# A change to a kernel

A Trainium2 kernel in Tile for eight cores. Each change is traced through the code before it is run; then its result is given, and at the end why.

## The reference

~~~python
import numpy as np
import jax
import jax.numpy as jnp
def _softmax(x, axis=-1):
    return jax.nn.softmax(x, axis=axis)
def _gelu(x):
    return jax.nn.gelu(x, approximate=True)
def _silu(x):
    return jax.nn.silu(x)
def _sigmoid(x):
    return jax.nn.sigmoid(x)
def _layernorm(x, axis=-1, eps=1e-05):
    m = jnp.mean(x, axis=axis, keepdims=True)
    v = jnp.var(x, axis=axis, keepdims=True)
    return (x - m) / jnp.sqrt(v + eps)
def _scatter_add(tgt, idx, src, axis=0):
    return tgt.at[idx].add(src)
def _segment_sum(src, seg, n):
    return jax.ops.segment_sum(src, seg, n)
kernel_name = 'mk_prb_d1_jaxref_r2_11a9bf'
def setup_float32(seed: int=0):
    np.random.seed(seed)
    _w = jnp.asarray
    def _L0_attn_setup():
        import jax, jax.numpy as jnp
        import numpy as np
        B, S, E = (2, 1024, 512)
        H, W_SIZE = (16, 128)
        D = E // H
        key = jax.random.key(0)
        ks = jax.random.split(key, 7)
        std = 1.0 / np.sqrt(E)
        return {'x': jax.random.normal(ks[0], (B, S, E), dtype=jnp.float32), 'Wq': jax.random.normal(ks[1], (E, E), dtype=jnp.float32) * std, 'bq': jax.random.normal(ks[2], (E,), dtype=jnp.float32) * std, 'Wk': jax.random.normal(ks[3], (E, E), dtype=jnp.float32) * std, 'bk': jax.random.normal(ks[4], (E,), dtype=jnp.float32) * std, 'Wv': jax.random.normal(ks[5], (E, E), dtype=jnp.float32) * std, 'bv': jax.random.normal(ks[6], (E,), dtype=jnp.float32) * std}
    _L0_attn_in = _L0_attn_setup()
    def _L0_ffn_setup():
        import math
        import jax, jax.numpy as jnp
        import numpy as np
        CAPACITY_FACTOR = 1.25
        key = jax.random.key(0)
        ks = jax.random.split(key, 5)
        B, S, H, F, E = (4, 2048, 512, 512, 32)
        scale_in = 1.0 / math.sqrt(H)
        scale_mid = 1.0 / math.sqrt(F)
        return {'x': jax.random.normal(ks[0], (B, S, H), dtype=jnp.float32), 'w_router': jax.random.normal(ks[1], (H, E), dtype=jnp.float32) * scale_in, 'w_gate': jax.random.normal(ks[2], (E, H, F), dtype=jnp.float32) * scale_in, 'w_up': jax.random.normal(ks[3], (E, H, F), dtype=jnp.float32) * scale_in, 'w_down': jax.random.normal(ks[4], (E, F, H), dtype=jnp.float32) * scale_mid}
    _L0_ffn_in = _L0_ffn_setup()
    _d = {'L0_attn_x': _L0_attn_in['x'], 'L0_attn_Wq': _L0_attn_in['Wq'], 'L0_attn_bq': _L0_attn_in['bq'], 'L0_attn_Wk': _L0_attn_in['Wk'], 'L0_attn_bk': _L0_attn_in['bk'], 'L0_attn_Wv': _L0_attn_in['Wv'], 'L0_attn_bv': _L0_attn_in['bv'], 'L0_ffn_w_router': _L0_ffn_in['w_router'], 'L0_ffn_w_gate': _L0_ffn_in['w_gate'], 'L0_ffn_w_up': _L0_ffn_in['w_up'], 'L0_ffn_w_down': _L0_ffn_in['w_down']}
    _x0 = _d['L0_attn_x']
    _d['L0_attn_x'] = jax.random.normal(jax.random.fold_in(jax.random.key(0), 1), (8, 1024, 512), dtype=_x0.dtype)
    del _x0
    return _d
def reference_float32(L0_attn_x, L0_attn_Wq, L0_attn_bq, L0_attn_Wk, L0_attn_bk, L0_attn_Wv, L0_attn_bv, L0_ffn_w_router, L0_ffn_w_gate, L0_ffn_w_up, L0_ffn_w_down):
    def _L0_attn_ref(x, Wq, bq, Wk, bk, Wv, bv):
        import jax, jax.numpy as jnp
        import numpy as np
        B, S, E = (2, 1024, 512)
        H, W_SIZE = (16, 128)
        D = E // H
        b, s, e = x.shape
        scale = jnp.float32(D) ** (-0.5)
        q = (x @ Wq.T + bq).reshape(b, H, s, D)
        k = (x @ Wk.T + bk).reshape(b, H, s, D)
        v = (x @ Wv.T + bv).reshape(b, H, s, D)
        i = jnp.arange(s)[:, None]
        j = jnp.arange(s)[None, :]
        mask = (j >= i - W_SIZE) & (j < i + W_SIZE)
        qk = jnp.einsum('bhid,bhjd->bhij', q, k)
        scores = jnp.where(mask, qk, 0.0) * scale
        probs = jax.nn.softmax(scores, axis=-1)
        out = jnp.einsum('bhij,bhjd->bhid', probs, v)
        out = out.transpose(0, 2, 1, 3).reshape(b, s, e)
        return out
    def _L0_ffn_ref(x, w_router, w_gate, w_up, w_down):
        import math
        import jax, jax.numpy as jnp
        import numpy as np
        CAPACITY_FACTOR = 1.25
        B, S, H = x.shape
        E = w_gate.shape[0]
        T = B * S
        C = int(math.ceil(CAPACITY_FACTOR * T / E))
        xt = x.reshape(T, H)
        logits = xt @ w_router
        probs = jax.nn.softmax(logits, axis=-1)
        top1 = jnp.argmax(probs, axis=-1)
        gate = jnp.take_along_axis(probs, top1[:, None], axis=1)[:, 0]
        onehot = jax.nn.one_hot(top1, E, dtype=jnp.int32)
        pos = jnp.cumsum(onehot, axis=0)[jnp.arange(T), top1] - 1
        accepted = pos < C
        slot = jnp.where(accepted, top1 * C + pos, E * C)
        buf = jnp.zeros((E * C + 1, H), dtype=x.dtype).at[slot].set(xt)
        buf = buf[:E * C].reshape(E, C, H)
        g = jnp.einsum('ech,ehf->ecf', buf, w_gate)
        u = jnp.einsum('ech,ehf->ecf', buf, w_up)
        y = jnp.einsum('ecf,efh->ech', jax.nn.silu(g) * u, w_down)
        out_tok = y.reshape(E * C, H)[jnp.clip(slot, 0, E * C - 1)]
        out_tok = jnp.where(accepted[:, None], out_tok * gate[:, None], 0.0)
        return (xt + out_tok).reshape(B, S, H)
    x = L0_attn_x
    xn = _layernorm(x, axis=-1)
    x = x + _L0_attn_ref(xn, L0_attn_Wq, L0_attn_bq, L0_attn_Wk, L0_attn_bk, L0_attn_Wv, L0_attn_bv) + _L0_ffn_ref(xn, L0_ffn_w_router, L0_ffn_w_gate, L0_ffn_w_up, L0_ffn_w_down)
    return x
_drawn_inputs = setup_float32
def setup_float32(seed=0):
    import zlib
    import numpy as np
    out = dict(_drawn_inputs(seed))
    spreads = {}
    factors = {'L0_attn_Wq': 2.833, 'L0_attn_bq': 8.0, 'L0_attn_bk': 8.0, 'L0_attn_bv': 8.0}
    for name, (base, spread) in spreads.items():
        noise = np.random.default_rng([zlib.crc32(name.encode()), seed]).standard_normal(out[name].shape)
        drawn = base * np.exp(spread * noise) if base else spread * noise
        out[name] = jnp.asarray(drawn.astype(out[name].dtype))
    for name, factor in factors.items():
        out[name] = (out[name] * factor).astype(out[name].dtype)
    return out
def setup_inputs():
    return {k: jnp.asarray(v).astype(jnp.bfloat16) for k, v in setup_float32(0).items()}
def reference(**inputs):
    out = reference_float32(**{k: v.astype(jnp.float32) for k, v in inputs.items()})
    return jax.tree.map(lambda v: v.astype(jnp.bfloat16), out)
~~~

## The kernel

This version passes the check below. Parts that the changes do not touch are left out, as marked.

~~~python
from contextlib import ExitStack
import concourse.bass as bass
import concourse.tile as tile
from concourse import mybir
from concourse.kernels.custom_comms.operand import get_peer_info
from concourse.libnrt import ArmIdentity
from concourse.masks import make_identity
BF = mybir.dt.bfloat16
F32 = mybir.dt.float32
I32 = mybir.dt.int32
U32 = mybir.dt.uint32
ALU = mybir.AluOpType
ACTF = mybir.ActivationFunctionType
AX = mybir.AxisListType
P = 128
NB = 8
E = 512
H = 16
D = 32
NE = 32
EL = 4
C = 320
CR = 321
G8 = [list(range(8))]
SCALE = float(D) ** -0.5
CORES = {}
# ... lines 27 to 29 left out
def input_shard_spec():
    shard = ("core_a", "core_b", "hbm")
    return {
        "L0_ffn_w_gate": (shard, None, None),
        "L0_ffn_w_up": (shard, None, None),
        "L0_ffn_w_down": (shard, None, None),
    }
def kernel(tc, ins, outs):
# ... lines 38 to 45 left out
    with ctx:
        const = ctx.enter_context(tc.tile_pool(name="const", bufs=1))
        big = ctx.enter_context(tc.tile_pool(name="big", bufs=1))
        work = ctx.enter_context(tc.tile_pool(name="work", bufs=2))
        ppool = ctx.enter_context(tc.tile_pool(name="pp", bufs=4))
        spsum = ctx.enter_context(tc.tile_pool(name="sps", bufs=2, space=bass.MemoryType.PSUM))
        mpsum = ctx.enter_context(tc.tile_pool(name="mps", bufs=4, space=bass.MemoryType.PSUM))
        def mm_tile(shape, dt=F32):
            return mpsum.tile(shape, dt, name="mm", tag="mm")
        man = ctx.enter_context(tc.manual_schedule(engines={mybir.EngineType.PE, mybir.EngineType.Activation,
                                                            mybir.EngineType.DVE, mybir.EngineType.Pool}))
        wr = const.tile([P, 4, NE], BF, name="wr")
        nc.scalar.dma_start(out=wr[:], in_=ins["L0_ffn_w_router"][:, :].rearrange("(t p) e -> p t e", p=P))
        xs = big.tile([P, NB, E], BF, name="xs")
# ... lines 60 to 64 left out
        wall = ppool.tile([P, 3, 4, E], BF, name="wall", tag="pt")
        for m, n in enumerate(("Wq", "Wk", "Wv")):
            nc.sync.dma_start(out=wall[:, m], in_=ins["L0_attn_" + n][:, :].rearrange("(t p) k -> p t k", p=P))
        braw = const.tile([16, 3, D], BF, name="braw")
        for m, n in enumerate(("bq", "bk", "bv")):
            nc.sync.dma_start(out=braw[:, m, :], in_=ins["L0_attn_" + n][:].rearrange("(c d) -> c d", d=D))
        arena = big.tile([P, 34816], BF, name="arena")
        wexp = arena[:, 0:24576].rearrange("p (e m t f) -> p e m t f", e=EL, m=3, t=4)
        xg = arena[:, 24576:29696].rearrange("p (g f) -> p g f", g=10)
        xgT = arena[:, 29696:34816].rearrange("p (t s) -> p t s", t=4)
# ... lines 75 to 81 left out
        def load_experts(which, behind):
            for el, k in which:
                n = ("w_gate", "w_up", "w_down")[k]
                d = nc.sync.dma_start(out=wexp[:, el, k], in_=ins["L0_ffn_" + n][el, :, :].rearrange("(t p) f -> p t f", p=P))
                if behind is None:
                    continue
                tc.add_manual_dep(d.ins, behind.ins.name, mybir.DependencyInfo(mybir.DependencyClass.Sync, mybir.DependencyReason.DATA),
                                  reason="leave the queues to more urgent transfers")
        load_experts([(0, 0), (0, 1)], None)
        ident = const.tile([P, P], BF, name="ident")
        make_identity(nc, ident[:])
        ones = const.tile([P, P], BF, name="ones")
        nc.vector.memset(ones[:], 1.0)
        warm = const.tile([P, 1], F32, name="warm")
        nc.vector.memset(warm[:], 0.0)
        nc.scalar.activation(out=warm[:], in_=warm[:], func=ACTF.Exp)
        desc32 = const.tile([P, NE], F32, name="desc32")
        nc.gpsimd.iota(desc32[:], pattern=[[-1, NE]], base=NE, channel_multiplier=0, allow_small_or_imprecise_dtypes=True)
        i8 = const.tile([P, 8], F32, name="i8")
        nc.gpsimd.iota(i8[:], pattern=[[1, 8]], base=0, channel_multiplier=0, allow_small_or_imprecise_dtypes=True)
        mhalf = const.tile([P, NB], F32, name="mhalf")
        nc.gpsimd.memset(mhalf[:], -0.5)
        tri = const.tile([P, P], BF, name="tri")
        nc.gpsimd.affine_select(out=tri[:], in_=ones[:], pattern=[[1, P]], compare_op=ALU.is_gt, fill=0.0,
                                base=0, channel_multiplier=-1)
        iotap = const.tile([P, 1], F32, name="iotap")
        nc.gpsimd.iota(iotap[:], pattern=[[0, 1]], base=0, channel_multiplier=1, allow_small_or_imprecise_dtypes=True)
        nc.gpsimd.iota(lo_ref, pattern=[[1, 64], [0, 64]], base=0, channel_multiplier=0, allow_small_or_imprecise_dtypes=True)
        descb = const.tile([P, NE], BF, name="descb")
        nc.vector.tensor_copy(descb[:], desc32[:])
        identf = const.tile([P, P], F32, name="identf")
        nc.vector.tensor_copy(identf[:], ident[:])
        myc = const.tile([P, EL], F32, name="myc")
        nc.vector.tensor_copy(myc[:], desc32[:, bass.ds(pid_v * EL, EL)])
        slot0 = const.tile([P, 1], F32, name="slot0")
        nc.vector.tensor_scalar(out=slot0[:], in0=myc[:, 0:1], scalar1=512.0, scalar2=None, op0=ALU.mult)
        before = const.tile([P, 8], F32, name="before")
        nc.vector.tensor_copy(before[:, 0:1], i8[:, bass.ds(pid_v, 1)])
        nc.vector.tensor_scalar(out=before[:], in0=i8[:], scalar1=before[:, 0:1], scalar2=None, op0=ALU.is_lt)
        for _ in range(7):
            idle = mm_tile([P, 4, P])
            nc.tensor.matmul(idle[:], lhsT=ones[:], rhs=ones[:].unsqueeze(1).to_broadcast([P, 4, P]), start=True, stop=True)
        csum = mm_tile([P, NE])
        for kt in range(4):
            nc.tensor.matmul(csum[:], lhsT=ones[:], rhs=wr[:, kt, :], start=(kt == 0), stop=(kt == 3))
        wc = const.tile([P, 4, NE], F32, name="wc")
        csb = const.tile([P, NE], F32, name="csb")
        nc.vector.tensor_scalar(out=csb[:], in0=csum[:], scalar1=-1.0 / E, scalar2=None, op0=ALU.mult)
        nc.vector.tensor_tensor(out=wc[:], in0=wr[:], in1=csb[:].unsqueeze(1).to_broadcast([P, 4, NE]), op=ALU.add)
        whi = const.tile([P, 4, NE], BF, name="whi")
        nc.vector.tensor_copy(whi[:], wc[:])
        wlo = const.tile([P, 4, NE], BF, name="wlo")
        nc.vector.tensor_tensor(out=wlo[:], in0=wc[:], in1=whi[:], op=ALU.subtract)
        xT = ppool.tile([P, 4, NB * P], BF, name="xT", tag="pt")
        logit = big.tile([P, NB, NE], F32, name="logit")
        mx = big.tile([P, NB], F32, name="mx")
        m2 = big.tile([P, NB], F32, name="m2")
        t0 = big.tile([P, NB, NE], BF, name="t0")
        oneh = big.tile([P, NB, NE], BF, name="oneh")
        xn = big.tile([P, NB, E], BF, name="xn", tag="xn")
        xnT = big.tile([P, 4, NB * P], BF, name="xnT")
        st = big.tile([P, NB, 6], F32, name="st")
        mv = big.tile([P, NB, 2], F32, name="mv")
        rs = big.tile([P, NB], F32, name="rs")
        def raw_transposes(blk):
            pt = mm_tile([P, 4, P], BF)
            for kt in range(4):
                nc.tensor.transpose(pt[:, kt, :], xs[:, blk, kt * P:(kt + 1) * P], ident[:])
            nc.scalar.copy(xT[:, :, blk * P:(blk + 1) * P], pt[:])
        lg = spsum.tile([P, NB, NE], F32, name="lg", tag="sp")
        def route(blk):
            for kt in range(4):
                for w in (whi, wlo):
                    nc.tensor.matmul(lg[:, blk, :], lhsT=xT[:, kt, blk * P:(blk + 1) * P], rhs=w[:, kt, :],
                                     start=(kt == 0 and w is whi), stop=(kt == 3 and w is wlo))
        def choose():
            nc.vector.tensor_reduce(out=mx[:], in_=lg[:], axis=AX.X, op=ALU.max)
            nc.vector.tensor_tensor(out=t0[:], in0=lg[:], in1=mx[:].unsqueeze(2).to_broadcast([P, NB, NE]), op=ALU.is_equal)
            nc.vector.tensor_tensor(out=t0[:], in0=t0[:], in1=descb[:].unsqueeze(1).to_broadcast([P, NB, NE]), op=ALU.mult)
            nc.vector.tensor_reduce(out=m2[:], in_=t0[:], axis=AX.X, op=ALU.max)
            nc.vector.tensor_tensor(out=oneh[:], in0=t0[:], in1=m2[:].unsqueeze(2).to_broadcast([P, NB, NE]), op=ALU.is_equal)
        def rstd(dst, var, n):
            nc.gpsimd.tensor_scalar(out=dst, in0=var, scalar1=1e-5, scalar2=None, op0=ALU.add)
            nc.gpsimd.tensor_tensor(out=dst, in0=dst, in1=mhalf[:, 0:n], op=ALU.pow)
        def normalise(b):
            nc.vector.tensor_scalar(out=xn[:, b, :], in0=xs[:, b, :], scalar1=mv[:, b, 0:1], scalar2=rs[:, b:b + 1],
                                    op0=ALU.subtract, op1=ALU.mult)
        def xn_transposes(b, eng):
            pt = mm_tile([P, 4, P], BF)
            for kt in range(4):
                nc.tensor.transpose(pt[:, kt, :], xn[:, b, kt * P:(kt + 1) * P], ident[:])
            eng(xnT[:, :, b * P:(b + 1) * P], pt[:])
        wT = ppool.tile([P, 3, 4, E], BF, name="wT", tag="pt")
        vT = ppool.tile([P, 4, NB * P], BF, name="vT", tag="pt")
        def w_transposes(m, kt, eng):
            pt = mm_tile([P, 4, P], BF)
            for et in range(4):
                nc.tensor.transpose(pt[:, et, :], wall[:, m, et, kt * P:(kt + 1) * P], ident[:])
            eng(wT[:, m, kt, :], pt[:].rearrange("p a b -> p (a b)"))
        act_copy, dve_copy = nc.scalar.copy, nc.vector.tensor_copy
        raw_transposes(0)
# ... lines 183 to 199 left out
        rstd(rs[:, 6:8], mv[:, 6:8, 1], 2)
        nc.gpsimd.iota(hi_ref, pattern=[[8, 4], [1, 5], [0, 64]], base=0, channel_multiplier=0, allow_small_or_imprecise_dtypes=True)
        nc.gpsimd.iota(c_ref, pattern=[[0, 20], [1, 64]], base=0, channel_multiplier=0, allow_small_or_imprecise_dtypes=True)
        w_transposes(0, 0, act_copy)
        w_transposes(0, 1, act_copy)
# ... lines 205 to 214 left out
        bias16 = const.tile([P, 3, 16], F32, name="bias16")
        brep = const.tile([16, 3, 4, D], BF, name="brep")
# ... lines 217 to 222 left out
        comb = const.tile([104, 2, 10], F32, name="comb")
# ... lines 224 to 228 left out
        qT = big.tile([P, 4, NB * P], BF, name="qT")
        kT = big.tile([P, 4, NB * P], BF, name="kT")
        xv = xnT[:].rearrange("p k (q j t) -> p k q j t", q=4, j=4)
        def project(m, dst, c0):
            dv = dst[:].rearrange("p q (t c) -> p c q t", c=16)
            pt = mm_tile([P, 2, 4, 64])
            for c2 in range(2):
                for kt in range(4):
                    for j in range(4):
                        nc.tensor.matmul(pt[32 * j:32 * j + 32, c2, :, :],
                                         lhsT=wT[:, m, kt, (c0 + c2) * D:(c0 + c2 + 1) * D],
                                         rhs=xv[:, kt, :, j, :], start=(kt == 0), stop=(kt == 3))
            for c2 in range(2):
                c = c0 + c2
                if m == 2 and c2:
                    nc.vector.tensor_scalar(out=dv[:, c], in0=pt[:, c2], scalar1=bias16[:, m, c:c + 1], scalar2=None, op0=ALU.add)
                else:
                    nc.scalar.activation(out=dv[:, c], in_=pt[:, c2], func=ACTF.Identity, bias=bias16[:, m, c:c + 1])
        units = [(0, qT, c0) for c0 in range(0, 16, 2)] + [(1, kT, c0) for c0 in range(0, 16, 2)] + [(2, vT, c0) for c0 in range(0, 16, 2)]
        def qk(n):
            for _ in range(n):
                if units:
                    project(*units.pop(0))
        choose()
        qk(1)
# ... lines 254 to 260 left out
        pay = big.tile([NB, P + NE], F32, name="pay")
        nc.vector.tensor_copy(pay[:, 0:P], ct[:])
        paid = nc.vector.tensor_copy(pay[:, P:P + NE], cn[:])
        rec = big.tile([NB, 8, P + NE], F32, name="rec")
# ... lines 265 to 273 left out
        selcol = const.tile([P, NB, 40], BF, name="selcol")
# ... lines 275 to 278 left out
        far8 = const.tile([40, 3, NB], F32, name="far8")
        far = const.tile([40, NB, P], BF, name="far")
        stk = const.tile([40, 2, 8 * (D + 1)], BF, name="stk")
        hi40 = const.tile([40, 2, 8 * (D + 1)], BF, name="hi40")
        v1 = big.tile([P, NB, H, D + 1], BF, name="v1")
        nc.gpsimd.memset(far8[:], 0.0)
        nc.gpsimd.memset(stk[:], 0.0)
        for r0 in (0, 32):
            nc.gpsimd.iota(far8[r0:r0 + 8, 0, :], pattern=[[1, NB]], base=0, channel_multiplier=-1, allow_small_or_imprecise_dtypes=True)
            fr = far8[r0:r0 + 8]
            nc.gpsimd.tensor_tensor(out=fr[:, 1], in0=fr[:, 0], in1=fr[:, 0], op=ALU.mult)
            nc.gpsimd.tensor_scalar(out=fr[:, 2], in0=fr[:, 1], scalar1=1.5, scalar2=None, op0=ALU.is_ge)
        nc.gpsimd.memset(v1[:, :, :, D:D + 1], 1.0)
        tks = big.tile([104, 64], F32, name="tks")
# ... lines 293 to 296 left out
        eqm = big.tile([P, 64, EL], BF, name="eqm")
        nc.vector.tensor_tensor(out=eqm[:], in0=cps[:].unsqueeze(2).to_broadcast([P, 64, EL]),
                                in1=myc[:].unsqueeze(1).to_broadcast([P, 64, EL]), op=ALU.is_equal)
        qk(1)
        tot = mm_tile([64, EL])
        for el in range(EL):
            nc.tensor.matmul(tot[:, el:el + 1], lhsT=eqm[:, :, el], rhs=ones[:, 0:1], start=True, stop=True)
        slb = big.tile([P, 64], F32, name="slb")
        nc.vector.tensor_scalar(out=slb[:], in0=cps[:], scalar1=-512.0, scalar2=slot0[:, 0:1], op0=ALU.mult, op1=ALU.add)
        totm = big.tile([64, 64, EL], BF, name="totm")
        nc.vector.tensor_tensor(out=totm[:], in0=tri[0:64, 0:64].unsqueeze(2).to_broadcast([64, 64, EL]),
                                in1=tot[:].unsqueeze(1).to_broadcast([64, 64, EL]), op=ALU.mult)
        qk(1)
        pos = mm_tile([P, 64, EL])
        nc.tensor.matmul(pos[:], lhsT=tri[:], rhs=eqm[:], start=True, stop=False)
        nc.tensor.matmul(pos[:], lhsT=ones[0:64, :], rhs=totm[:], start=False, stop=True)
        selp = big.tile([P, NB, NE], F32, name="selp")
        posm = selp[:].rearrange("p b (c e) -> p (b c) e", e=EL)
        nc.vector.scalar_tensor_tensor(out=posm, in0=pos[:], scalar=511.0, in1=eqm[:], op0=ALU.min, op1=ALU.mult)
        red = big.tile([P, 64], F32, name="red")
        nc.vector.tensor_reduce(out=red[:], in_=posm, axis=AX.X, op=ALU.add)
        sli = big.tile([P, 64], I32, name="sli")
        nc.vector.tensor_tensor(out=sli[:], in0=red[:], in1=slb[:], op=ALU.add)
        hii = big.tile([P, 64], I32, name="hii")
        nc.vector.tensor_scalar(out=hii[:], in0=sli[:], scalar1=6, scalar2=None, op0=ALU.logical_shift_right)
        hif = big.tile([P, 64], BF, name="hif")
# ... lines 323 to 327 left out
        loi = big.tile([P, 64], I32, name="loi")
        nc.vector.tensor_scalar(out=loi[:], in0=sli[:], scalar1=63, scalar2=None, op0=ALU.bitwise_and)
        lof = big.tile([P, 64], BF, name="lof")
# ... lines 331 to 346 left out
        for o in range(2):
            nc.tensor.matmul(ti[64 * o:64 * o + 64, :], lhsT=tks[:], rhs=comb[:, o, :], start=True, stop=True)
        idx = big.tile([P, 10], U32, name="idx")
        nc.vector.tensor_copy(idx[:], ti[:])
        onesf = const.tile([1, P], F32, name="onesf")
        nc.vector.memset(onesf[:], 1.0)
        cb = big.tile([1, 8, NE], F32, name="cb")
        cbs = big.tile([1, NE], F32, name="cbs")
        bmys = big.tile([P, 1, NE], F32, name="bmys")
        gpos = big.tile([P, NB], F32, name="gpos")
        yrow = big.tile([P, NB], U32, name="yrow")
        gs = big.tile([P, NB], F32, name="gs")
        gate = big.tile([P, NB], F32, name="gate")
        def result_rows():
            nc.vector.tensor_tensor(out=cb[:], in0=rec[0:1, :, P:P + NE], in1=before[0:1, :].unsqueeze(2).to_broadcast([1, 8, NE]), op=ALU.mult)
            nc.vector.tensor_reduce(out=cbs[:], in_=cb[:].rearrange("p c e -> p e c"), axis=AX.X, op=ALU.add)
            bmy = mm_tile([P, NE])
            nc.tensor.matmul(bmy[:], lhsT=onesf[:], rhs=cbs[:], start=True, stop=True)
            nc.vector.tensor_copy(bmys[:, 0], bmy[:])
            pc = mm_tile([P, NB, NE])
            for b in range(NB - 1):
                nc.tensor.matmul(pc[:, b + 1:NB, :], lhsT=ones[:],
                                 rhs=oneh[:, b:b + 1, :].to_broadcast([P, NB - 1 - b, NE]),
                                 start=(b == 0), stop=False, skip_group_check=True)
            nc.tensor.matmul(pc[:], lhsT=tri[:], rhs=oneh[:], start=False, stop=True, skip_group_check=True)
            nc.vector.tensor_tensor(out=selp[:], in0=pc[:], in1=bmys[:].to_broadcast([P, NB, NE]), op=ALU.add)
        def result_rows2():
            nc.vector.tensor_tensor(out=selp[:], in0=selp[:], in1=oneh[:], op=ALU.mult)
            nc.vector.tensor_reduce(out=gpos[:], in_=selp[:], axis=AX.X, op=ALU.add)
            nc.vector.tensor_scalar(out=gpos[:], in0=gpos[:], scalar1=float(C), scalar2=float(CR * NE), op0=ALU.min, op1=ALU.add)
            nc.vector.scalar_tensor_tensor(out=yrow[:], in0=m2[:], scalar=-float(CR), in1=gpos[:], op0=ALU.mult, op1=ALU.add)
            ex = selp
            nc.vector.tensor_tensor(out=ex[:], in0=logit[:], in1=mx[:].unsqueeze(2).to_broadcast([P, NB, NE]), op=ALU.subtract)
            nc.vector.tensor_tensor(out=ex[:], in0=ex[:], in1=rs[:].unsqueeze(2).to_broadcast([P, NB, NE]), op=ALU.mult)
            nc.scalar.activation(out=ex[:], in_=ex[:], func=ACTF.Exp)
            nc.vector.tensor_reduce(out=gs[:], in_=ex[:], axis=AX.X, op=ALU.add)
            nc.vector.reciprocal(gate[:], gs[:])
        stm = big.tile([P, 10, 6], F32, name="stm")
        mvm = big.tile([P, 10, 2], F32, name="mvm")
        rsm = big.tile([P, 10], F32, name="rsm")
        def gather(g0, g1):
            for g in range(g0, g1):
                last = nc.gpsimd.indirect_dma_start(out=xg[:, g, :], out_offset=None, in_=xflat,
                                                    in_offset=bass.IndirectOffsetOnAxis(ap=idx[:, g:g + 1], axis=0))
            return last
        def row_stats(g0, g1):
            for g in range(g0, g1):
                nc.vector.bn_stats(stm[:, g, :], xg[:, g, :])
                last = nc.vector.bn_aggr(mvm[:, g, :], stm[:, g, :])
            rstd(rsm[:, g0:g1], mvm[:, g0:g1, 1], g1 - g0)
            return last
        def row_norm(g0, g1):
            res = []
            for g in range(g0, g1):
                xq = work.tile([P, E], BF, name="xq", bufs=3)
                nc.vector.tensor_scalar(out=xq[:], in0=xg[:, g, :], scalar1=mvm[:, g, 0:1], scalar2=rsm[:, g:g + 1],
                                        op0=ALU.subtract, op1=ALU.mult)
                res.append((g, xq))
            return res
        def row_transposes(rows):
            for g, xq in rows:
                pt = mm_tile([P, 4, P], BF)
                for kt in range(4):
                    nc.tensor.transpose(pt[:, kt, :], xq[:, kt * P:(kt + 1) * P], ident[:])
                nc.vector.tensor_copy(xgT[:, :, g * P:(g + 1) * P], pt[:])
        rsum = logit[:, 0:4, :].rearrange("p a (b c d e) -> p (a b) c d e", b=2, c=2, e=1)
        base = xs
        pts = {}
        def p_tile(jb):
            if 2 <= jb < 5:
                return arena[:, (jb - 2) * 6144:(jb - 1) * 6144].rearrange("p (h i) -> p h i", h=H)
            t = ppool.tile([P, H, 3 * P], BF, name="pt", tag="pt")
            return t[:]
        def s_pair(jb, q):
            i0 = max(jb - 1, 0)
            n = (min(jb + 2, NB) - i0) * P
            if q == 0:
                pts[jb] = p_tile(jb)
            pt = pts[jb]
            sps = [spsum.tile([P, 2, 512], F32, name="sp", tag="sp") for _ in range(2)]
            for r in range(4):
                nc.tensor.matmul(sps[r // 2][:, r % 2, 0:n], lhsT=kT[r * D:(r + 1) * D, q, jb * P:(jb + 1) * P],
                                 rhs=qT[r * D:(r + 1) * D, q, i0 * P:i0 * P + n], start=True, stop=True)
            c0 = (i0 - jb + 1) * P
            for u in range(2):
                h = 4 * q + 2 * u
                nc.scalar.activation(out=pt[:, h:h + 2, c0:c0 + n], in_=sps[u][:, :, 0:n], func=ACTF.Exp, scale=SCALE)
            if q % 2:
                hs = slice(4 * q - 4, 4 * q + 4)
                if jb > 0:
                    nc.gpsimd.affine_select(out=pt[:, hs, 0:P], in_=pt[:, hs, 0:P], pattern=[[0, 8], [1, P]],
                                            compare_op=ALU.is_gt, fill=1.0, base=0, channel_multiplier=-1)
                if jb < NB - 1:
                    nc.gpsimd.affine_select(out=pt[:, hs, 2 * P:3 * P], in_=pt[:, hs, 2 * P:3 * P], pattern=[[0, 8], [-1, P]],
                                            compare_op=ALU.is_ge, fill=1.0, base=0, channel_multiplier=1)
        def pv(ib):
            at = work.tile([P, 2, 8, D], BF, name="at")
            for hh in range(2):
                po = mm_tile([P, 8, D + 1])
                nc.tensor.matmul(po[:], lhsT=far[:, ib, :], rhs=stk[:, hh, :], start=True, stop=False, skip_group_check=True)
                for hl in range(8):
                    h = hh * 8 + hl
                    for kb in range(max(ib - 1, 0), min(ib + 2, NB)):
                        cc0 = (ib - kb + 1) * P
                        nc.tensor.matmul(po[:, hl, :], lhsT=pts[kb][:, h, cc0:cc0 + P], rhs=v1[:, kb, h, :],
                                         start=False, stop=(hl == 7 and kb == min(ib + 1, NB - 1)), skip_group_check=True)
                ri = rsum[:, ib, hh]
                nc.vector.reciprocal(ri, po[:, :, D:D + 1])
                nc.vector.tensor_tensor(out=at[:, hh], in0=po[:, :, 0:D], in1=ri.to_broadcast([P, 8, D]), op=ALU.mult)
                if hh:
                    nc.vector.tensor_tensor(out=base[:, ib, :], in0=at[:].rearrange("p a h d -> p (a h d)"), in1=base[:, ib, :], op=ALU.add)
                if s_todo and (s_todo[0][0] < 7 or ib > 1):
                    s_some()
        s_todo = [(jb, q) for jb in range(NB) for q in range(4)]
        def s_some(n=1):
            for _ in range(n):
                if s_todo:
                    s_pair(*s_todo.pop(0))
        gather(0, 6)
        qk(1)
        w_transposes(2, 0, act_copy)
        result_rows()
        qk(1)
        w_transposes(2, 1, act_copy)
        row_stats(0, 3)
        later = gather(6, 10)
        qk(1)
        w_transposes(2, 2, act_copy)
        qk(1)
        w_transposes(2, 3, act_copy)
        load_experts([(2, 0), (2, 1), (2, 2), (3, 0), (3, 1), (3, 2)], later)
        ybuf = nc.dram_tensor("ybuf", [8, EL, CR, E], BF)
        rows = row_norm(0, 3)
        row_transposes(rows)
        while len(units) > 8:
            qk(1)
        result_rows2()
        row_stats(3, 5)
        def values():
            vs = [mm_tile([40, 8 * (D + 1)]) for _ in range(2)]
            for jb in range(NB + 1):
                if jb < NB:
                    pt = mm_tile([P, 4, P], BF)
                    for q in range(4):
                        nc.tensor.transpose(pt[:, q, :], vT[:, q, jb * P:(jb + 1) * P], ident[:])
                    nc.vector.tensor_copy(v1[:, jb, :, 0:D], pt[:].rearrange("p q (j d) -> p (q j) d", d=D))
                if jb > 0:
                    for hh in range(2):
                        nc.tensor.matmul(vs[hh][:], lhsT=selcol[:, jb - 1, :], rhs=v1[:, jb - 1, hh * 8:(hh + 1) * 8, :],
                                         start=(jb == 1), stop=(jb == NB))
                if jb % 3 == 1:
                    s_some()
            for hh in range(2):
                nc.vector.tensor_copy(hi40[:, hh, :], vs[hh][:])
                nc.vector.tensor_copy(stk[0:8, hh, :], hi40[0:8, hh, :])
                nc.vector.tensor_tensor(out=stk[32:40, hh, :], in0=vs[hh][32:40, :], in1=hi40[32:40, hh, :], op=ALU.subtract)
        def down(el, hv, dst, pieces, ys):
            with tc.collective(replica_groups=G8, shared_outs=[dst], sems=len(pieces), stream="y") as cc:
                for (ca, cb), sem in zip(pieces, cc.sems):
                    for c in range(ca, cb):
                        down_piece(el, c, hv, ys)
                    d = dst[:, :, ca * E:cb * E]
                    cc.remote_dma_broadcast_einops(d, ys[:, ca:cb].rearrange("p c h -> p (c h)"), remote_sem=sem,
                                                   repeat="R p f -> S R p f")
                    cc.wait_inc(sem, 16, acquire=[d])
        def down_piece(el, c, hv, ys):
            if True:
                py = mm_tile([P, E])
                for ft in range(4):
                    nc.tensor.matmul(py[0:107, :], lhsT=hv[:, ft, c, :], rhs=wexp[:, el, 2, ft, :], start=(ft == 0), stop=(ft == 3))
                if c == 0 or (c == 2 and el < EL - 1):
                    s_some()
                if c == 1:
                    nc.scalar.copy(ys[:, c, :], py[0:107, :])
                else:
                    nc.vector.tensor_copy(ys[:, c, :], py[0:107, :])
        for el in range(EL):
            hT = work.tile([P, 4, CR], BF, name="hT")
            nc.vector.memset(hT[:, :, C:CR], 0.0)
            for ft in range(4):
                pg = mm_tile([P, C])
                for kt in range(4):
                    nc.tensor.matmul(pg[:], lhsT=wexp[:, el, 0, kt, ft * P:(ft + 1) * P], rhs=xgT[:, kt, el * C:(el + 1) * C],
                                     start=(kt == 0), stop=(kt == 3))
                pu = mm_tile([P, C])
                for kt in range(4):
                    nc.tensor.matmul(pu[:], lhsT=wexp[:, el, 1, kt, ft * P:(ft + 1) * P], rhs=xgT[:, kt, el * C:(el + 1) * C],
                                     start=(kt == 0), stop=(kt == 3))
                th = work.tile([P, C], BF, name="th")
                nc.scalar.activation(out=th[:], in_=pg[:], func=ACTF.Tanh, scale=0.5)
                sg = work.tile([P, C], BF, name="sg")
                nc.vector.scalar_tensor_tensor(out=sg[:], in0=th[:], scalar=1.0, in1=pg[:], op0=ALU.add, op1=ALU.mult)
                nc.vector.scalar_tensor_tensor(out=hT[:, ft, 0:C], in0=sg[:], scalar=0.5, in1=pu[:], op0=ALU.mult, op1=ALU.mult)
                if ft < 2 or (ft == 2 and el in (1, 3)):
                    s_some()
                if el in (1, 2):
                    b = (el - 1) * 4 + ft
                    nc.gpsimd.tensor_tensor(out=xs[:, b, :], in0=xs[:, b, :], in1=xn[:, b, :], op=ALU.add)
                if ft == 3 and el == 1:
                    nc.gpsimd.tensor_copy(far[:], far8[:, 2, :].unsqueeze(2).to_broadcast([40, NB, P]))
                if ft == 1 and el < EL - 1:
                    rows = row_norm(*((3, 5), (5, 8), (8, 10))[el])
            if el < EL - 1:
                row_transposes(rows)
            qk((2, 3, 3, 0)[el])
            if el < 3:
                s_some()
            ys = work.tile([107, 3, E], BF, name="ys", bufs=1)
            hv = hT[:].rearrange("p t (m c) -> p t c m", c=3)
            dst = ybuf[:, el, :, :].rearrange("r (m c) h -> r m (c h)", c=3)
            pieces = ((0, 1), (1, 3)) if el == EL - 1 else ((0, 3),)
            down(el, hv, dst, pieces, ys)
            if el < 2:
                row_stats(*((5, 8), (8, 10))[el])
        yga = big.tile([P, 4, E], BF, name="yga")
        ygb = big.tile([P, 4, E], BF, name="ygb", tag="xn")
        def gather_results(ib):
            nc.gpsimd.indirect_dma_start(out=(yga if ib < 4 else ygb)[:, ib % 4, :], out_offset=None, in_=ybuf[:, :, :, :].rearrange("r e s h -> (r e s) h"),
                                         in_offset=bass.IndirectOffsetOnAxis(ap=yrow[:, ib:ib + 1], axis=0))
        def finish_tile(cc, s, ib):
            bs = base[:, ib, :]
            nc.vector.scalar_tensor_tensor(out=slots[ib][:, 0, :], in0=(yga if ib < 4 else ygb)[:, ib % 4, :], scalar=gate[:, ib:ib + 1], in1=bs,
                                           op0=ALU.mult, op1=ALU.add)
            send_tile(cc, s, ib, slots[ib][:, 0, :])
        def send_tile(cc, s, ib, bs, local=None):
# ... lines 572 to 580 left out
                        cc.wait_entry_barrier(synchronizes=[])
                    if local is not None:
                        nc.gpsimd.tensor_copy(local, bs)
                    n = sum(bin(get_peer_info(CORES[root + k], arm.pa).peer_dma_mask).count("1") for k in range(1, 8))
                    cc.wait_inc(s, n, acquire=[slots[ib][:, 1:8]])
            nc.sync.dma_start(out=out[:, ib * P:(ib + 1) * P, :].rearrange("b p e -> p b e"), in_=slots[ib])
        def pv_next(ib):
            while s_todo and s_todo[0][0] <= ib + 1:
                s_some()
            pv(ib)
        slots = [recv[:, 0], recv[:, 1], recv[:, 2], recv[:, 3], xnT[:].rearrange("p k (r f) -> p (k r) f", f=E),
                 pts[1].rearrange("p h i -> p (h i)")[:, 0:8 * E].rearrange("p (r f) -> p r f", f=E)]
        slots += [arena[:, k:k + 8 * E].rearrange("p (r f) -> p r f", f=E) for k in (0, 6144)]
        rounds = ((0, 5), (5, 3))
        qk(9)
        for ib0, n in rounds:
            with tc.collective(replica_groups=G8, shared_outs=slots[ib0:ib0 + n], sems=n, stream=("o", ib0), alternate_barrier_sems=True) as cc:
                if ib0 == 0:
                    values()
                    gather_results(0)
                    pv_next(0)
                    gather_results(1)
                for ib in range(ib0, ib0 + n):
                    finish_tile(cc, cc.sems[ib - ib0], ib)
                    if ib + 2 < NB:
                        gather_results(ib + 2)
                    if ib + 1 < NB:
                        pv_next(ib + 1)
        good = t0[:, 0:4, :].rearrange("p a b -> p (a b)")
        nc.vector.tensor_scalar(out=good, in0=logit[:, 0:4, :].rearrange("p a b -> p (a b)"), scalar1=1e-30, scalar2=None, op0=ALU.is_ge)
        gp = mm_tile([NB, NB * H])
        nc.tensor.matmul(gp[:], lhsT=ones[:, 0:NB], rhs=good, start=True, stop=True)
        gf = pay[:, 0:16]
        nc.vector.tensor_reduce(out=gf[:, 0:1], in_=gp[:], axis=AX.X, op=ALU.add)
        nc.vector.tensor_copy(gf[:, 1:16], gf[:, 0:1].to_broadcast([NB, 15]))
# ... lines 616 to 620 left out
        gm = const.tile([NB, 1], F32, name="gm")
        nc.vector.tensor_reduce(out=gm[:], in_=gr[:, :, 0], axis=AX.X, op=ALU.min)
        unsafe = const.tile([NB, 1], I32, name="unsafe")
        nc.vector.tensor_scalar(out=unsafe[:], in0=gm[:], scalar1=float(P * NB * H), scalar2=None, op0=ALU.is_lt)
        fb = ppool.tile([P, 3072], F32, name="fb", tag="pt")
        fo = ppool.tile([P, NB, E], BF, name="fo", tag="pt")
# ... lines 627 to 637 left out
        def exact_tile(ib):
            nc.sync.dma_start(out=xf, in_=x[bass.ds(pid_sp, 1), ib * P:(ib + 1) * P, :].rearrange("o p e -> p (o e)"))
            for hh in range(2):
                fp = mm_tile([P, 8, D + 1])
                nc.tensor.matmul(fp[:], lhsT=far[:, ib, :], rhs=stk[:, hh, :], start=True, stop=True)
                nc.vector.tensor_copy(fs[:, hh * 8:hh * 8 + 8, :], fp[:])
            j0, j1 = max(ib - 1, 0), min(ib + 2, NB)
            n = (j1 - j0) * P
            for h in range(H):
                q, r = divmod(h, 4)
                sp = mm_tile([P, 384])
                nc.tensor.matmul(sp[:, 0:n], lhsT=qT[r * D:(r + 1) * D, q, ib * P:(ib + 1) * P],
                                 rhs=kT[r * D:(r + 1) * D, q, j0 * P:j1 * P], start=True, stop=True)
                nc.vector.tensor_scalar(out=sv[:, 0:n], in0=sp[:, 0:n], scalar1=SCALE, scalar2=None, op0=ALU.mult)
                if ib > 0:
                    nc.gpsimd.affine_select(out=sv[:, 0:P], in_=sv[:, 0:P], pattern=[[1, P]], compare_op=ALU.is_ge, fill=0.0,
                                            base=0, channel_multiplier=-1)
                if ib < NB - 1:
                    nc.gpsimd.affine_select(out=sv[:, n - P:n], in_=sv[:, n - P:n], pattern=[[-1, P]], compare_op=ALU.is_gt, fill=0.0,
                                            base=0, channel_multiplier=1)
                nc.vector.tensor_reduce(out=nm, in_=sv[:, 0:n], axis=AX.X, op=ALU.max)
                nc.vector.tensor_scalar(out=nm, in0=nm, scalar1=0.0, scalar2=-1.0, op0=ALU.max, op1=ALU.mult)
                nc.scalar.activation(out=pb[:, 0:n], in_=sv[:, 0:n], func=ACTF.Exp, bias=nm)
                nc.scalar.activation(out=e0, in_=nm, func=ACTF.Exp)
# ... lines 662 to 664 left out
                nc.vector.tensor_copy(pT[:, 0:n], tp[:, 0:n])
                po = mm_tile([P, D + 1])
                for k in range(j1 - j0):
                    nc.tensor.matmul(po[:], lhsT=pT[:, k * P:(k + 1) * P], rhs=v1[:, j0 + k, h, :], start=(k == 0), stop=(k == j1 - j0 - 1))
                nc.vector.scalar_tensor_tensor(out=ov, in0=fs[:, h, :], scalar=e0, in1=po[:], op0=ALU.mult, op1=ALU.add)
                nc.vector.reciprocal(ov[:, D:D + 1], ov[:, D:D + 1])
                nc.vector.tensor_scalar(out=acc[:, h * D:(h + 1) * D], in0=ov[:, 0:D], scalar1=ov[:, D:D + 1], scalar2=None, op0=ALU.mult)
# ... lines 672 to 677 left out
        with tc.If(flag > 0):
            for ib0, n in rounds:
                with tc.collective(replica_groups=G8, shared_outs=slots[ib0:ib0 + n], sems=n, stream=("o", ib0), alternate_barrier_sems=True) as cc:
                    for ib in range(ib0, ib0 + n):
                        exact_tile(ib)
                        send_tile(cc, cc.sems[ib - ib0], ib, fo[:, ib, :], slots[ib][:, 0, :])
~~~

## The check

Each version is built for the chip and then run in the instruction-level simulator with its race detector on. The run must end, and the outputs must be finite and agree with the reference within bounds. A version can fail by a data race, a semaphore race, a deadlock, NaN or inf, wrong values, a read of memory that it has not written, or a refusal by the build. The simulator fills memory that was never written with NaN and refuses most reads of bytes that still belong to an earlier tile. Tile gives a tile its slot at its first write; tiles of one tag take their slots in the order in which the code first writes them, while other ready work may be reordered; a deadlock over slots is found when the kernel is built. The race detector takes semaphore waits and drains, with what follows from them, as order. Queue order serves between TensorE's matmuls and transposes, except in the row-tile case below; on another engine it does not order a compute instruction's write after an earlier compute instruction's read, whatever the distance. It also counts as data races, when nothing orders them, two engines on one PSUM bank and 32-partition quadrant, reads included; two matmuls from different row tiles of one tiling mode into one bank and quadrant; and two Pool instructions in which different Q7 cores both read or both write the same 16 partitions, the cores being counted from each operand's start partition. A wait on an engine's compute instruction covers its earlier compute instructions. Most reads of SBUF or PSUM bytes last written under another tensor's name are refused, padding included.

## Change 1, to the kernel above

~~~diff
--- before.py
+++ after.py
@@ -375,6 +375,7 @@
             nc.vector.tensor_reduce(out=gpos[:], in_=selp[:], axis=AX.X, op=ALU.add)
             nc.vector.tensor_scalar(out=gpos[:], in0=gpos[:], scalar1=float(C), scalar2=float(CR * NE), op0=ALU.min, op1=ALU.add)
             nc.vector.scalar_tensor_tensor(out=yrow[:], in0=m2[:], scalar=-float(CR), in1=gpos[:], op0=ALU.mult, op1=ALU.add)
+        def result_gates():
             ex = selp
             nc.vector.tensor_tensor(out=ex[:], in0=logit[:], in1=mx[:].unsqueeze(2).to_broadcast([P, NB, NE]), op=ALU.subtract)
             nc.vector.tensor_tensor(out=ex[:], in0=ex[:], in1=rs[:].unsqueeze(2).to_broadcast([P, NB, NE]), op=ALU.mult)
@@ -432,6 +433,12 @@
                 h = 4 * q + 2 * u
                 nc.scalar.activation(out=pt[:, h:h + 2, c0:c0 + n], in_=sps[u][:, :, 0:n], func=ACTF.Exp, scale=SCALE)
             if q % 2:
+                unmasked.append((jb, q))
+        unmasked = []
+        def mask_scores(upto=NB):
+            while unmasked and unmasked[0][0] <= upto:
+                jb, q = unmasked.pop(0)
+                pt = pts[jb]
                 hs = slice(4 * q - 4, 4 * q + 4)
                 if jb > 0:
                     nc.gpsimd.affine_select(out=pt[:, hs, 0:P], in_=pt[:, hs, 0:P], pattern=[[0, 8], [1, P]],
@@ -443,19 +450,19 @@
             at = work.tile([P, 2, 8, D], BF, name="at")
             for hh in range(2):
                 po = mm_tile([P, 8, D + 1])
-                nc.tensor.matmul(po[:], lhsT=far[:, ib, :], rhs=stk[:, hh, :], start=True, stop=False, skip_group_check=True)
                 for hl in range(8):
                     h = hh * 8 + hl
                     for kb in range(max(ib - 1, 0), min(ib + 2, NB)):
                         cc0 = (ib - kb + 1) * P
                         nc.tensor.matmul(po[:, hl, :], lhsT=pts[kb][:, h, cc0:cc0 + P], rhs=v1[:, kb, h, :],
-                                         start=False, stop=(hl == 7 and kb == min(ib + 1, NB - 1)), skip_group_check=True)
+                                         start=(kb == max(ib - 1, 0)), stop=False, skip_group_check=True)
+                nc.tensor.matmul(po[:], lhsT=far[:, ib, :], rhs=stk[:, hh, :], start=False, stop=True, skip_group_check=True)
                 ri = rsum[:, ib, hh]
                 nc.vector.reciprocal(ri, po[:, :, D:D + 1])
                 nc.vector.tensor_tensor(out=at[:, hh], in0=po[:, :, 0:D], in1=ri.to_broadcast([P, 8, D]), op=ALU.mult)
                 if hh:
                     nc.vector.tensor_tensor(out=base[:, ib, :], in0=at[:].rearrange("p a h d -> p (a h d)"), in1=base[:, ib, :], op=ALU.add)
-                if s_todo and (s_todo[0][0] < 7 or ib > 1):
+                if ib > 0 and s_todo and (s_todo[0][0] < 7 or ib > 1):
                     s_some()
         s_todo = [(jb, q) for jb in range(NB) for q in range(4)]
         def s_some(n=1):
@@ -480,8 +487,6 @@
         row_transposes(rows)
         while len(units) > 8:
             qk(1)
-        result_rows2()
-        row_stats(3, 5)
         def values():
             vs = [mm_tile([40, 8 * (D + 1)]) for _ in range(2)]
             for jb in range(NB + 1):
@@ -494,7 +499,7 @@
                     for hh in range(2):
                         nc.tensor.matmul(vs[hh][:], lhsT=selcol[:, jb - 1, :], rhs=v1[:, jb - 1, hh * 8:(hh + 1) * 8, :],
                                          start=(jb == 1), stop=(jb == NB))
-                if jb % 3 == 1:
+                if jb in (1, 3, 5, 8) and s_todo[0][0] < 7 - (jb < 8):
                     s_some()
             for hh in range(2):
                 nc.vector.tensor_copy(hi40[:, hh, :], vs[hh][:])
@@ -514,7 +519,7 @@
                 py = mm_tile([P, E])
                 for ft in range(4):
                     nc.tensor.matmul(py[0:107, :], lhsT=hv[:, ft, c, :], rhs=wexp[:, el, 2, ft, :], start=(ft == 0), stop=(ft == 3))
-                if c == 0 or (c == 2 and el < EL - 1):
+                if c < 2 + (el in (0, 1, 3)):
                     s_some()
                 if c == 1:
                     nc.scalar.copy(ys[:, c, :], py[0:107, :])
@@ -537,27 +542,34 @@
                 sg = work.tile([P, C], BF, name="sg")
                 nc.vector.scalar_tensor_tensor(out=sg[:], in0=th[:], scalar=1.0, in1=pg[:], op0=ALU.add, op1=ALU.mult)
                 nc.vector.scalar_tensor_tensor(out=hT[:, ft, 0:C], in0=sg[:], scalar=0.5, in1=pu[:], op0=ALU.mult, op1=ALU.mult)
-                if ft < 2 or (ft == 2 and el in (1, 3)):
+                if ft < 2 or (ft == 2 and el == 0):
                     s_some()
+                mask_scores()
+                if el == 0 and ft == 0:
+                    row_stats(3, 5)
+                if el == 2 and ft == 3:
+                    result_rows2()
                 if el in (1, 2):
                     b = (el - 1) * 4 + ft
                     nc.gpsimd.tensor_tensor(out=xs[:, b, :], in0=xs[:, b, :], in1=xn[:, b, :], op=ALU.add)
                 if ft == 3 and el == 1:
                     nc.gpsimd.tensor_copy(far[:], far8[:, 2, :].unsqueeze(2).to_broadcast([40, NB, P]))
-                if ft == 1 and el < EL - 1:
+                if ft == 2 and el < EL - 1:
                     rows = row_norm(*((3, 5), (5, 8), (8, 10))[el])
             if el < EL - 1:
                 row_transposes(rows)
             qk((2, 3, 3, 0)[el])
-            if el < 3:
-                s_some()
+            s_some()
             ys = work.tile([107, 3, E], BF, name="ys", bufs=1)
             hv = hT[:].rearrange("p t (m c) -> p t c m", c=3)
             dst = ybuf[:, el, :, :].rearrange("r (m c) h -> r m (c h)", c=3)
             pieces = ((0, 1), (1, 3)) if el == EL - 1 else ((0, 3),)
             down(el, hv, dst, pieces, ys)
+            mask_scores()
             if el < 2:
                 row_stats(*((5, 8), (8, 10))[el])
+            elif el == 2:
+                result_gates()
         yga = big.tile([P, 4, E], BF, name="yga")
         ygb = big.tile([P, 4, E], BF, name="ygb", tag="xn")
         def gather_results(ib):
@@ -587,6 +599,7 @@
         def pv_next(ib):
             while s_todo and s_todo[0][0] <= ib + 1:
                 s_some()
+            mask_scores(ib + 1)
             pv(ib)
         slots = [recv[:, 0], recv[:, 1], recv[:, 2], recv[:, 3], xnT[:].rearrange("p k (r f) -> p (k r) f", f=E),
                  pts[1].rearrange("p h i -> p (h i)")[:, 0:8 * E].rearrange("p (r f) -> p r f", f=E)]
@@ -597,13 +610,13 @@
             with tc.collective(replica_groups=G8, shared_outs=slots[ib0:ib0 + n], sems=n, stream=("o", ib0), alternate_barrier_sems=True) as cc:
                 if ib0 == 0:
                     values()
+                    mask_scores(5)
                     gather_results(0)
                     pv_next(0)
-                    gather_results(1)
                 for ib in range(ib0, ib0 + n):
                     finish_tile(cc, cc.sems[ib - ib0], ib)
-                    if ib + 2 < NB:
-                        gather_results(ib + 2)
+                    for b in ((1, 2), (3, 4), (5, 6, 7), (), (), (), (), ())[ib]:
+                        gather_results(b)
                     if ib + 1 < NB:
                         pv_next(ib + 1)
         good = t0[:, 0:4, :].rearrange("p a b -> p (a b)")
~~~

### Trace

**1. Hunks, in order.**
- `result_rows2` is split. The `ex = selp` part becomes `result_gates`, touching selp, logit, mx, rs, gs and gate.
- `s_pair` defers its two `affine_select` calls to `mask_scores`, through the list `unmasked`.
- `pv`: the `far`/`stk` matmul moves from first to last in each `po` bank, the flags change, and `s_some` is skipped at ib 0.
- `result_rows2()` and `row_stats(3, 5)` leave the prologue.
- `values`, `down_piece` and the expert loop: new counts of `s_some`. These touch tag "pt", the arena, and the sp slots.
- `row_norm` moves from ft 1 to ft 2. `mask_scores`, `row_stats(3, 5)`, `result_rows2` and `result_gates` gain new call places.
- The final rounds: `mask_scores(5)`, `mask_scores(ib + 1)`, and a new order of `gather_results`.

**2. Split and moved statistics.** Is anything read before it is written, or overwritten early? `result_rows2` at el 2, ft 3 reads selp, which `result_rows` wrote in the prologue, and writes yrow. The first `gather_results(0)` comes after the expert loop. `result_gates` runs after el 2's `down`, uses selp as scratch only once gpos has been reduced, and reads logit. The alias `rsum = logit[:, 0:4, :]...` is first written in `pv(0)`, later. gate is first read by `finish_tile(…, 0)`. `row_stats(3, 5)` at el 0, ft 0 precedes `row_norm(3, 5)` at ft 2, and `row_transposes(rows)` follows the ft loop, before el 1 reads columns 320 to 639 of xgT. The prologue covers groups 0 to 2, that is columns 0 to 383, enough for el 0's 320. Closed.

**3. Count of score pairs against the arena.** Pairs are numbered 4·jb + q.
- el 0: ft 0, 1, 2 give 0 to 2; after `qk`, 3; c = 0, 1, 2 give 4 to 6.
- el 1: ft gives 7 and 8; then 9; c gives 10 to 12.
- el 2: ft gives 13 and 14; then 15; c = 0, 1 give 16 and 17.
- el 3: ft gives 18 and 19; then 20; c gives 21 to 23.

`p_tile` puts jb 2, 3, 4 over the weights of experts 0, 1, 2. Pair 8 (jb 2) follows all of el 0. Pair 12 (jb 3) is issued after the c = 2 matmuls, the last readers of expert 1.

Pair 16 (jb 4) is the suspicious one: it is written while el 2's c = 1 and c = 2 still need `wexp[:, 2, 2]`. That third matrix begins 4096 elements into the 6144-element area. q = 0 writes heads 0 to 3, elements 0 to 1535; q = 1 ends at 3071. Both stay in the gate and up matrices, already consumed. Pair 18 reaches 4607, but only after el 2's `down`. Closed by `c < 2 + (el in (0, 1, 3))`.

**4. Slots of tag "pt".** First writes run wall, xT, wT, pts[0], vT, pts[1], pts[5], pts[6], pts[7]. There are four slots, so could pair 20 wait for wT for ever? The eight remaining units end with `qk` counts 2 + 3 + 3, the last in el 2, so wT is free before el 3.

pts[6] needs vT's slot. In `values`, s_todo starts at (6, 0): at jb 1, 3 and 5 the test `6 < 6` fails, and at jb 8 `6 < 7` holds. By then the eight transposes of vT are issued (the last block at iteration 7). pts[7] is first touched in `pv(2)`, hh 1, since (6,1) and (6,2) go in `pv(1)` and (6,3) in `pv(2)`, hh 0. pts[0] had its last readers in `pv(1)`. No cycle.

**5. Deferred masks.** Is every tile masked before its `pv`? Pairs through (5, 3) are pushed by el 3, and the `mask_scores()` after `down` empties the list. (6, 1) and (6, 3) are pushed by the end of `pv(2)`; `pv_next(5)` calls `mask_scores(6)` before `pv(5)`, the first reader of pts[6]. (7, 1) and (7, 3) come in `pv(3)` and `pv(4)`, and `mask_scores(7)` precedes `pv(6)`. The selects all start at partition 0, so each Pool core keeps its own partitions.

**6. Gathers.** Tile 0 is gathered before `finish_tile` 0; 1 and 2 after it; 3 and 4 after tile 1; 5, 6, 7 after tile 2. Each precedes its `finish_tile`. ygb shares tag "xn"; xn's last printed reads are the Pool additions in el 2. The synchronisation inside `send_tile` is partly left out, so it is not judged.

**7. The flags in `pv`.** `po` is `[P, 8, D + 1]` in fp32: 8 · 33 · 4 = 1056 bytes, one bank, all four quadrants. Earlier, one `start=True` matmul covered all 264 columns, and every later matmul had `start=False`. Now each head has `start=(kb == max(ib - 1, 0))`, and the closing matmul is

`nc.tensor.matmul(po[:], lhsT=far[:, ib, :], rhs=stk[:, hh, :], start=False, stop=True, ...)`

Does the closing matmul still add to every head? The Trainium skill's PSUM page states that a matmul marked first clears the written-bits of the whole 2 KiB bank on the quadrants it writes, whichever columns it names; data stays, and a later matmul without the mark overwrites where a bit is clear.

By hand for ib 0, hh 0:
- hl 0: kb 0 clears the bank and sets columns 0–32; kb 1 adds. Correct partial sum.
- hl 1: kb 0 clears the bank, columns 0–32 included, and sets 33–65; kb 1 adds.
- A middle trip, hl 4: bits are set only on columns 132–164.
- hl 7: kb 0 clears again and sets 231–263; kb 1 adds.

Each head's own sum is right, because its two or three matmuls are consecutive. But before the closing matmul only columns 231–263 carry bits. The closing matmul therefore adds on head 7 and overwrites columns 0–230. Heads 0 to 6 lose their local probabilities entirely. The same holds for ib 3 (three key blocks) and ib 7, and for hh 1. `skip_group_check=True` means the group check does not speak, and TensorE order makes the result the same on every schedule.

**8. What shows.** For those heads `po` holds only the far value sums and the far count. The printed code gives far blocks where the squared distance is at least 1.5: six blocks for ib 0, five for ib 3. The denominator should then be about 768 or 640, not zero, so the reciprocal is finite and no NaN appears. The `good` test (`>= 1e-30`) passes, so the exact fallback does not replace the tiles. Fourteen of sixteen heads become a plain mean of far values in place of a softmax with local scores, under Wq scaled by 2.833. That is no rounding difference.

**9. Other access around `pv`.** The far matmul has 40 rows starting at partition 0 and the value matmuls 128 rows also at 0, so no two different row tiles of one mode meet in the bank. The reciprocal reads `po` after the closing matmul, by the tracked dependency. No race is added.

**10. Weighing.** Arena, slots, masks and gathers hold on the printed lines. The one certain fault is step 7: per-head starts in a shared bank followed by a whole-bank accumulate. Nothing earlier stops the run, so the forecast is finite but wrong outputs.

Verdict before the run: it gives wrong values (chance of passing: 4 in 100).

### Result

The version gave wrong values.

~~~text
AssertionError: relative error 2.149106e-01 > 2e-2
assert 0.2149105869520501 < 0.02
~~~

## Trying a fix

Step 7 found it: per-head starts in `pv` leave written-bits only on head 7, so the closing far matmul overwrites heads 0 to 6. That is the relative error 2.149106e-01 against 2e-2. One start per `po` bank, at `hl == 0`, keeps the far matmul last.

~~~diff
--- before.py
+++ after.py
@@ -456,5 +456,5 @@
                         cc0 = (ib - kb + 1) * P
                         nc.tensor.matmul(po[:, hl, :], lhsT=pts[kb][:, h, cc0:cc0 + P], rhs=v1[:, kb, h, :],
-                                         start=(kb == max(ib - 1, 0)), stop=False, skip_group_check=True)
+                                         start=(hl == 0 and kb == max(ib - 1, 0)), stop=False, skip_group_check=True)
                 nc.tensor.matmul(po[:], lhsT=far[:, ib, :], rhs=stk[:, hh, :], start=False, stop=True, skip_group_check=True)
                 ri = rsum[:, ib, hh]
~~~

The first matmul of head 0 clears the bank in all four quadrants. Heads 1 to 7 then find clear bits, overwrite once and add; the closing matmul finds bits on all 264 columns and adds. This rests on TensorE queue order inside one bank, as `pc` in `result_rows` already does. Slots, masks and gathers stay as they ran. The remaining risk is a second value fault hidden under the large error, which seems small. Chance of passing: 94 in 100.

The patched version passed the check.

The pass confirms that one start per `po` bank, at `hl == 0`, gives values within the bound. It cures the fault and gives up no part of change 1 but the start in each head; the `far` matmul stays last, and no ordering is added. The forecast's second value fault did not show, though the moved masks and gathers were tested only together; the patched version was not run on a chip. The printed lines show no other place to mend.

## Why change 1 failed

The deciding rule comes from the Trainium skill's PSUM page: a matmul marked first clears the written-bits, not the data, of the whole bank on the quadrants it writes, and an unmarked matmul overwrites where a bit is clear. Before change 1 these lines were protected because the only `start=True` stood first, over all 264 columns.

By the same page trn2 raises no error here, so a chip would return wrong numbers too (not run).

The trace in hindsight. Step 7 decided it. In step 4 the "eight transposes" of vT are eight blocks of four transposes each, which leaves its order unchanged. Recounted and found to hold: head 4 at columns 132–164, far counts 768 for ib 0 and 640 for ib 3, fourteen of sixteen heads, pairs 0 to 23 over the four experts, and (7, 0) in `pv(2)`, hh 1.

Step 8's claim that the exact fallback stays off rests partly on left-out lines between `good` and `flag`, and its far counts on the left-out lines that fill `selcol`. Step 6 left `send_tile` open. The patched version passes and, outside the `start` expression, keeps the rest of change 1, so in the simulator the arena reuse, deferred masks, slot order and new gather order hold together. The trace named no second fault, and none appeared.

To carry over. When a whole-bank accumulating matmul is moved from first to last, check that only the first matmul issued in that bank and quadrant carries the start flag; a start per column group clears the other groups' written-bits, and the closing matmul then replaces their sums.
